# A change to a kernel

A Trainium2 kernel in raw Bass. Each change is traced through the code before it is run; then its result is given, and at the end why.

## The inputs

From the reference program:

~~~python
kernel_name = 'mk_flamingo_gated_d1_seqx_r8_8afc83'
~~~

The reference program's inputs, by name, type and shape:

~~~text
x: float32 [32, 56, 128]
ctx_1024: float32 [32, 1500, 128]
g_xattn: float32 [1]
g_ffn: float32 [1]
L0_xattn_Wq: float32 [128, 128]
L0_xattn_bq: float32 [128]
L0_xattn_Wk: float32 [128, 128]
L0_xattn_bk: float32 [128]
L0_xattn_Wv: float32 [128, 128]
L0_xattn_bv: float32 [128]
L0_xattn_Wo: float32 [128, 128]
L0_xattn_bo: float32 [128]
L0_ffn_router_w: float32 [160, 128]
L0_ffn_expert_bias: float32 [160]
L0_ffn_w_gate: float32 [160, 64, 128]
L0_ffn_w_down: float32 [160, 128, 64]
L0_ffn_w_gate_shared: float32 [64, 128]
L0_ffn_w_down_shared: float32 [128, 64]
~~~

## The kernel

This version passes the check below. Parts that the changes do not touch are left out, as marked.

~~~python
import concourse.bass as bass
from concourse import mybir
from contextlib import ExitStack
def flamingo_gated_block(nc, x, ctx, g_xattn, g_ffn, Wq, bq, Wk, bk, Wv, bv, Wo, bo,
                         router_w, expert_bias, w_gate, w_down, w_gate_shared, w_down_shared, out):
    fp32 = mybir.dt.float32
    fp16 = mybir.dt.float16
    ALU = mybir.AluOpType
    ACT = mybir.ActivationFunctionType
    AX = mybir.AxisListType
    B, T, D = x.shape
    C = ctx.shape[1]
    H = 16
    d = D // H
    E, I, _ = w_gate.shape
# ... lines 16 to 20 left out
    N = B * T
    PT = 2 * T
    NP = B // 2
    HT = H * T
    KT = 12
    KP = C // KT
    NCH = 3
    CK = C // NCH
    TPC = KT // NCH
    MT = HT // 128
    HG = 4
    GC = HT // HG
# ... lines 33 to 36 left out
    NTC = 4
    TC = N // NTC
    PPC = NP // NTC
    EP = E // 2
# ... lines 41 to 51 left out
    LOGITS_AT = {(B + 1, 1): (0, 1), (B + 1, 2): (2, 3)}
    PROB_AT, TOP_AT, COMB_AT = (B + 1, 3), (B + 1, 4), (B + 1, 8)
    COMBT_AT = {(B + 1, 11): 0, (B + 2, 0): 1, (B + 2, 1): 2}
    stk = ExitStack()
    with stk:
        def sb(name, shape, dt=fp32):
            return stk.enter_context(nc.sbuf_tensor(name, shape, dt))
        def sem(name):
            return stk.enter_context(nc.semaphore(name))
# ... lines 61 to 67 stand in the diff
        wqT = sb("wqT", [D, D])
        woT = sb("woT", [D, D])
        wk_hi = sb("wk_hi", [D, D], fp16)
        wk_lo = sb("wk_lo", [D, D], fp16)
        wv_hi = sb("wv_hi", [D, D], fp16)
        wv_lo = sb("wv_lo", [D, D], fp16)
        wo_m = sb("wo_m", [128, 4, D])
# ... lines 75 to 87 left out
        q_hi = sb("q_hi", [D, N], fp16)
        q_lo = sb("q_lo", [D, N], fp16)
        q_stk = sb("q_stk", [128, HG, N], fp16)
        ctx_in = sb("ctx_in", [KP, 2, KT, D])
        ctT = sb("ctT", [D, 2, 2, C], fp16)
        kparts = sb("kparts", [D, 2, 2, C], fp16)
# ... lines 94 to 100 stand in the diff
        p_exp = sb("p_exp", [128, PR, HT])
        o_raw = sb("o_raw", [128, OC])
        rec = sb("rec", [PT, 2, 4])
        rec_wide = sb("rec_wide", [PT, 2, 128])
        o_nrm = sb("o_nrm", [128, 4, 2, T])
        w_in = sb("w_in", [128, WPP, 2, 128])
        w_out = sb("w_out", [128, WPP, 4, 128], fp16)
        w_ring = sb("w_ring", [128, WR, 4, 128], fp16)
# ... lines 109 to 141 left out
        bank = [stk.enter_context(nc.psum_tensor(f"bank{i}", [128, 512], fp32)) for i in range(8)]
        ST = [bank[0], bank[1]]
        SM = [bank[2], bank[3]]
        OB = bank[4]
        PJ = [bank[5], bank[6]]
        EB = bank[7]
        SH = bank[4]
        YB = [bank[0], bank[1], bank[2], bank[3]]
        ZB = [bank[4], bank[5], bank[6], bank[7]]
        TOKB = [PJ[1], PJ[1], PJ[1], bank[2]]
        LGB = [bank[2], bank[3], bank[5], bank[6], bank[3], bank[0]]
# ... lines 153 to 159 stand in the diff
            xf_cp xh_cp xl_cp lg_mm lg_biased prob_done top_done comb_done cb_tr cb_cp c_stored
            z_done s_done h_done hh_done hl_done dn_done y_cp y_tr fin_done stored dve_chain""".split()
# ... lines 162 to 168 stand in the diff
         xf_cp, xh_cp, xl_cp, lg_mm, lg_biased, prob_done, top_done, comb_done, cb_tr, cb_cp, c_stored,
         z_done, s_done, h_done, hh_done, hl_done, dn_done, y_cp, y_tr, fin_done, stored, dve_chain) = \
            [S[name] for name in names]
        ctx_here = [sem(f"ctx_here{i}") for i in range(2)]
        kst_here = [sem(f"kst_here{i}") for i in range(2)]
        row_here = [sem(f"row_here{i}") for i in range(2)]
        w_here = [sem(f"w_here{i}") for i in range(WPP)]
# ... lines 176 to 184 stand in the diff
        def num(hu):
            return hu[0] * 2 + hu[1]
        def on(step, n):
            return not isinstance(step[0], int) or 0 <= num(step) - n < B
        def until(eng, s, value):
            if not isinstance(value, int) or value > 0:
                eng.wait_ge(s, value)
        def attention(eng, body, loop_to=B, before={}):
            for s in range(4):
                if s in before:
                    before[s]()
                body((s // 2, s % 2))
            with eng.Fori(2, loop_to // 2) as h:
                body((h, 0))
                body((h, 1))
            for s in range(loop_to, B + 3):
                body((s // 2, s % 2))
        def aside(step, k, *stages):
            for at, stage in stages:
                if isinstance(step[0], int) and (num(step), k) == at:
# ... lines 205 to 211 stand in the diff
        def pj(step, kind, c):
            return PJ[(step[1] + 3 * c + "TKV".index(kind)) % 2]
        def row(ap):
            return ap.rearrange("(a n) -> a n", a=1)
# ... lines 216 to 219 left out
        def _(sp):
            def load_x(p0, p1, here):
                for b in range(2):
                    sp.dma_start(xt[b * T:(b + 1) * T, p0:p1, :],
                                 x.rearrange("(n b) t c -> b t n c", b=2)[b, :, p0:p1, :]).then_inc(here, 16)
# ... lines 225 to 229 left out
            sp.dma_start(ctx_in[:, 0, :, :], ctx[0].rearrange("(p j) c -> p j c", j=KT)).then_inc(ctx_here[0], 16)
            load_x(*REST, x_rest)
            sp.dma_start(bo_b[:, :], row(bo).to_broadcast([PT, D])).then_inc(small_in, 16)
            sp.dma_start(eb_b[:, :], row(expert_bias).to_broadcast([PT, E])).then_inc(small_in, 16)
            for n, g in enumerate((g_xattn, g_ffn)):
                sp.dma_start(g_raw[:, n:n + 1], row(g).to_broadcast([PT, 1])).then_inc(small_in, 16)
            sp.dma_start(ctx_in[:, 1, :, :], ctx[1].rearrange("(p j) c -> p j c", j=KT)).then_inc(ctx_here[1], 16)
# ... lines 237 to 259 stand in the diff
                    read, made = (b - 1) * (2 * KT), b * NCH + NCH
                    if not isinstance(h, int):
                        read, made = sp.to_reg(read), sp.to_reg(made)
# ... lines 263 to 285 stand in the diff
                sp.dma_start(w_ring[:, n, :, :], w_scratch[n]).then_inc(ring_here[n], 16)
            def weights_of(n, q, t0=0, t1=N):
                for a in range(2):
                    src = c_scratch[n:n + 1, a, t0:t1] if isinstance(n, int) else \
                        c_scratch[bass.ds(n, 1)].rearrange("o a t -> o (a t)")[:, a * N:(a + 1) * N]
                    sp.dma_start(c_ring[q][a * I:(a + 1) * I, t0:t1], src.to_broadcast([I, t1 - t0]))\
                      .then_inc(c_here[q], 16)
            for c0, c1 in ((0, NTC - 1), (NTC - 1, NTC)):
# ... lines 294 to 297 left out
                sp.wait_ge(pv_done, B * KT)
                sp.wait_ge(c_stored, 16 * c1)
# ... lines 300 to 310 left out
            for c in range(NTC):
                sp.wait_ge(fin_done, c + 1)
                for b in range(2):
                    sp.dma_start(out.rearrange("(n b) t c -> b t n c", b=2)[b, :, c * PPC:(c + 1) * PPC, :],
                                 xc[b * T:(b + 1) * T, c * PPC:(c + 1) * PPC, :]).then_inc(stored, 16)
            sp.wait_ge(stored, 16 * 2 * NTC)
        @block.gpsimd
        def _(pool):
            made = [0]
            def const(ins):
                made[0] += 1
                ins.then_inc(consts, 1)
                pool.wait_ge(consts, made[0])
# ... lines 324 to 327 left out
            def load_pair(step):
                for _, i in PREP_AT[step[1]]:
# ... lines 330 to 333 left out
                    pool.dma_start(w_in[:, i, 1, :].rearrange("p (e c) -> p e c", e=2),
                                   down_pairs[bass.ds(h * WPP + i, 1)].rearrange("a h e c -> h (a e) c"))\
                        .then_inc(w_here[i], 16)
            load_pair((0, 0))
            const(pool.memset(head_mask[:, :], 1.0))
            const(pool.affine_select(out=head_mask[:, :], in_=head_mask[:, :], compare_op=ALU.is_ge, fill=0.0,
                                     base=0, pattern=[[-d, H]], channel_multiplier=1))
# ... lines 341 to 348 stand in the diff
            assert made[0] == MASKS
            def store_pair(step):
                for _, i in PREP_AT[step[1]]:
                    h = step[0]
                    pool.wait_ge(w_hi_done, h * WPP + (i + 1))
                    pool.wait_ge(w_lo_done, h * WPP + (i + 1))
                    pool.dma_start(w_scratch[bass.ds(h * WPP + i, 1)].rearrange("a p b c -> p (a b) c"), w_out[:, i, :, :])\
                        .then_inc(w_stored[i], 16)
# ... lines 357 to 366 stand in the diff
                pool.tensor_tensor(xt[:, :, :], xt[:, :, :], bo_b[:, :].unsqueeze(1).to_broadcast([PT, NP, D]),
                                   ALU.add).then_inc(pre_done, 1)
            pool.wait_ge(q_hi_done, 1)
            def body(step):
                if on(step, 0):
                    h, u = step
                    b = num(step)
                    until(pool, sm_done, (b - 1) * (MT * NCH))
                    pool.tensor_tensor(q_blk[:, u, :, :],
                                       q_hi[:, bass.ds(b * T, T)].unsqueeze(1).to_broadcast([D, H, T]),
                                       head_mask[:, :].unsqueeze(2).to_broadcast([D, H, T]), ALU.mult)\
                        .then_inc(qblk_made, 1)
                if on(step, 1):
                    store_pair(back(step, 1))
                if on(step, -1):
                    load_pair(back(step, -1))
                if on(step, 1):
# ... lines 384 to 395 stand in the diff
                act.wait_ge(ln_sub, n)
                act.activation(sq, xc[:, p0:p1, :], ACT.Square).then_inc(ln_sq, 1)
            def load_root_table(n, sq, some):
                act.activation(sq[:, 0, 0:1], some, ACT.Sqrt).then_inc(table_loaded, 1)
                act.wait_ge(table_loaded, 1 if n == 1 else 2)
            def root(n, p0, p1):
                act.wait_ge(ln_var, n)
                act.activation(stat[:, 3, p0:p1], stat[:, 2, p0:p1], ACT.Sqrt).then_inc(ln_root, 1)
            def query_tokens(c0, c1):
                for c in range(c0, c1):
                    act.wait_ge(xn_tr, c + 1)
                    act.activation(xnT[:, c * TC:(c + 1) * TC], bank[c][:, 0:TC], ACT.Copy).then_inc(xn_cp, 1)
            def queries(c0, c1):
                for c in range(c0, c1):
                    act.wait_ge(q_mm, c + 1)
                    act.activation(q_hi[:, c * TC:(c + 1) * TC], bank[c][:, 0:TC],
                                   ACT.Identity, bias=bqs[:, 0:1], scale=QSCALE).then_inc(q_hi_done, 1)
            act.wait_ge(o_cleared, 2)
            load_root_table(1, sq_first, ones_d[0:PT, 0:1])
            square(1, sq_first, *FIRST)
            for n, w in enumerate((wqT, wk_hi, wv_hi, woT)):
                act.wait_ge(wp_tr, n + 1)
                act.activation(w[:, :], bank[n][:, 0:D], ACT.Copy).then_inc(wp_cp, 1)
# ... lines 419 to 424 left out
            def gates_and_shared():
                act.wait_ge(small_in, 16 * NSMALL)
                act.activation(tg[:, :], g_raw[:, :], ACT.Tanh).then_inc(gates_made, 1)
                act.wait_ge(cv_mm, 1)
                act.wait_ge(sh_tr, 3)
                act.activation(sg[:, 0, :], SH[:, 0:I], ACT.Copy).then_inc(sh_cp, 1)
                act.activation(sd[:, 0, :], SH[0:I, I:I + D], ACT.Copy).then_inc(sh_cp, 1)
                act.activation(rT[:, :], SH[:, I + D:I + D + E], ACT.Copy).then_inc(sh_cp, 1)
                act.wait_ge(consts, V_ONES)
            def body(step):
                for k in range(KT):
                    j, bt, there = tile_at(step, k, 0)
                    for f in range(2):
                        if there:
                            b = num(bt)
                            act.wait_ge(st_done, b * (2 * KT) + (2 * j + f + 1))
# ... lines 441 to 458 left out
            def tokens(c):
                act.wait_ge(xn_tr, NTC + c + 1)
                if c == 0:
                    act.wait_ge(qblk_made, B)
                act.activation(q_hi[:, c * TC:(c + 1) * TC], TOKB[c][:, 0:TC], ACT.Copy).then_inc(xh_cp, 1)
            def sigmoid(n, p0, p1):
                act.wait_ge(lg_biased, (p1 + 2) // 3)
                act.activation(prob[:, p0:p1, :], prob[:, p0:p1, :], ACT.Sigmoid).then_inc(prob_done, 1)
            def weights_out(c):
                if c == 0:
                    act.wait_ge(qst_made, B)
# ... lines 470 to 473 left out
            def values(bt, bank_v, c):
                u = bt[1]
                b = num(bt)
                act.wait_ge(vp_done, b * NCH + (c + 1))
# ... lines 478 to 485 left out
            def expert_weights(step, k):
                h, u = step
                for at, i in PREP_AT[u]:
                    if at == k and on(step, 0):
                        act.wait_ge(w_tr, h * WPP + (i + 1))
                        if not isinstance(h, int) or h > 0:
                            act.wait_ge(w_stored[i], h * 16)
                        act.activation(w_out[:, i, 0:4:2, :], EB[:, 0:256].rearrange("p (a b) -> p a b", a=2),
                                       ACT.Copy).then_inc(w_hi_done, 1)
            def evacuate(step, k):
                if k < 0 and on(step, 2):
                    b = num(back(step, 2))
# ... lines 498 to 504 stand in the diff
                    act.wait_ge(rec_done, b + 1)
                    act.activation(rec_wide[:, :, :].rearrange("p a (s r) -> p a s r", r=32),
                                   rec[:, :, :].unsqueeze(3).to_broadcast([PT, 2, 4, 32]), ACT.Copy)\
                       .then_inc(wide_done, 1)
                if k >= 0 and on(step, 0):
                    h, u = step
                    b = num(step)
                    c = k // TPC
                    if k % TPC == 0:
                        act.wait_ge(t_done, b * NCH + (c + 1))
                        act.activation(ctT[:, u, 0, c * CK:(c + 1) * CK], pj(step, "T", c)[:, 0:CK],
                                       ACT.Copy).then_inc(ct_hi, 1)
                    if k % TPC == 2:
                        act.wait_ge(kp_done, b * NCH + (c + 1))
# ... lines 519 to 525 stand in the diff
            load_root_table(4, sq_late, stat[:, 2, 0:1])
            square(4, sq_late, *LATE)
            root(4, *LATE)
            tokens(NTC - 1)
            sigmoid(2, *LATE)
            for t in range(NTC):
                act.wait_ge(z_done, t + 1)
                act.activation(h_f[0:I, t, :], ZB[t][0:I, 0:TC], ACT.Silu).then_inc(s_done, 1)
# ... lines 534 to 536 left out
            def silu(n, t, first=False):
# ... lines 538 to 541 left out
                act.activation(s_act[:, t % 2, :], ZB[t][:, 0:TC], ACT.Silu).then_inc(s_done, 1)
# ... lines 543 to 560 left out
            for c in range(NTC):
                act.wait_ge(dn_done, EP * NTC + (c + 1))
                act.activation(xnT[:, c * TC:(c + 1) * TC], YB[c][:, 0:TC], ACT.Copy).then_inc(y_cp, 1)
        @block.vector
        def _(dve):
# ... lines 566 to 571 left out
            v.memset(wo_m[:, :, :], 0.0).then_inc(o_cleared, 1)
            v.memset(ones_d[:, :], 1.0).then_inc(o_cleared, 1)
            def centre(p0, p1):
                link(v.reduce_sum(stat[:, 0, p0:p1], xt[:, p0:p1, :], axis=AX.X))
                link(v.tensor_scalar(stat[:, 1, p0:p1], stat[:, 0, p0:p1], -1.0 / D, None, ALU.mult))
                v.tensor_tensor(xc[:, p0:p1, :], xt[:, p0:p1, :],
                                stat[:, 1, p0:p1].unsqueeze(2).to_broadcast([PT, p1 - p0, D]),
                                ALU.add).then_inc(ln_sub, 1)
# ... lines 580 to 584 left out
            def scale(n, p0, p1):
                dve.wait_ge(ln_root, n)
                link(v.reciprocal(stat[:, 4, p0:p1], stat[:, 3, p0:p1]))
                v.tensor_tensor(xc[:, p0:p1, :], xc[:, p0:p1, :],
                                stat[:, 4, p0:p1].unsqueeze(2).to_broadcast([PT, p1 - p0, D]),
                                ALU.mult).then_inc(ln_done, 1)
            def queries(c0, c1):
                for c in range(c0, c1):
                    dve.wait_ge(q_hi_done, c + 1)
                    if c:
                        dve.wait_ge(q_lo_done, c)
                    link(v.tensor_scalar(q_tmp, bank[c][:, 0:TC], QSCALE, bqs[:, 0:1], ALU.mult, ALU.add))
                    v.tensor_tensor(q_lo[:, c * TC:(c + 1) * TC], q_tmp, q_hi[:, c * TC:(c + 1) * TC],
                                    ALU.subtract).then_inc(q_lo_done, 1)
# ... lines 599 to 601 left out
            for n, (lo, hi) in enumerate(((wk_lo, wk_hi), (wv_lo, wv_hi))):
                dve.wait_ge(wp_cp, n + 2)
# ... lines 604 to 608 left out
            dve.wait_ge(o_cleared, 2)
            v.tensor_scalar(bv_rep[:, :], ones_d[:, :], bvc[:, 0:1], None, ALU.mult).then_inc(bv_made, 1)
# ... lines 611 to 613 left out
            def constant_term():
                dve.wait_ge(small_in, 16 * NSMALL)
                dve.wait_ge(cv_mm, 1)
                dve.wait_ge(sh_cp, 3)
                link(v.tensor_tensor(bo_b[:, :], SH[0:PT, I + D + E:I + 2 * D + E], bo_b[:, :], ALU.add))
                dve.wait_ge(gates_made, 1)
                v.tensor_scalar(bo_b[:, :], bo_b[:, :], tg[:, 0:1], None, ALU.mult).then_inc(constant_made, 1)
                v.tensor_tensor(sg[:, 1, :], SH[:, 0:I], sg[:, 0, :], ALU.subtract).then_inc(sh_lo, 1)
                v.tensor_tensor(sd[:, 1, :], SH[0:I, I:I + D], sd[:, 0, :], ALU.subtract).then_inc(sh_lo, 1)
            def maxima(step, i):
                b = num(back(step, 1))
# ... lines 625 to 631 stand in the diff
                    for i in chunks_at(k, 0) if on(step, 1) else []:
                        maxima(step, i)
                    evacuate(step, k - 1)
                    if on(step, 3) and k == LAG:
                        b = num(back(step, 3))
                        dve.wait_ge(pv_done, b * KT + KT)
# ... lines 638 to 642 left out
                    if on(step, 1) and k == NEG_AT - 1:
                        b = num(back(step, 1))
                        dve.wait_ge(sm_maxed, b * (MT * NCH) + MT * NCH)
# ... lines 646 to 648 left out
                    aside(step, k, (CENTRE_REST_AT, centre_rest), (VAR_REST_AT, lambda: variance(2, sq_rest, *REST)),
                          (SCALE_REST_AT, lambda: scale(2, *REST)), (Q_REST_AT, lambda: queries(1, NTC)),
                          (CONSTANT_AT, constant_term),
                          (CENTRE_AT, lambda: centre(*EARLY)), (VAR_AT, lambda: variance(3, sq_early, *EARLY)),
                          (SCALE_AT, lambda: scale(3, *EARLY)),
                          *((at, lambda c=c: tokens(c)) for at, c in TOKENS_AT.items()),
                          *((at, lambda g=g: biased(g)) for at, g in LOGITS_AT.items()),
# ... lines 656 to 662 stand in the diff
                v.tensor_tensor(q_lo[:, cols], TOKB[c][:, 0:TC], q_hi[:, cols], ALU.subtract).then_inc(xl_cp, 1)
            def biased(groups):
                for q in groups:
# ... lines 666 to 672 stand in the diff
                                    eb_b[:, :].unsqueeze(1).to_broadcast([PT, n, E]), ALU.add).then_inc(lg_biased, 1)
            def largest(g, p0, p1):
                dve.wait_ge(prob_done, g)
                for n in range(p0, p1):
                    v.max(top[:, n, :], prob[:, n, :]).then_inc(top_done, 1)
                for n in range(p0, p1):
                    dve.wait_ge(top_done, 2 * p0 + (n - p0 + 1))
                    v.match_replace(comb[:, n, :], top[:, n, :], prob[:, n, :], 0.0).then_inc(top_done, 1)
            def router_weights(p0, p1):
# ... lines 682 to 685 left out
                dve.wait_ge(top_done, 2 * p1)
# ... lines 687 to 697 left out
            def evacuate(step, k):
                c = k // TPC
                if on(step, 3) and k == OUT_AT and back(step, 3)[1] == 1:
                    h = back(step, 3)[0]
                    dve.wait_ge(op_done, h + 1)
                    if isinstance(h, int) and h == 0:
                        dve.wait_ge(pre_done, 1)
                    v.scalar_tensor_tensor(out=xt[:, bass.ds(h, 1), :], in0=EB[0:PT, 0:D].unsqueeze(1),
                                           scalar=tg[:, 0:1], in1=xt[:, bass.ds(h, 1), :],
                                           op0=ALU.mult, op1=ALU.add).then_inc(x2_done, 1)
                if k >= 0 and on(step, 0):
                    h, u = step
                    b = num(step)
                    if k % TPC == 0:
                        dve.wait_ge(ct_hi, b * NCH + (c + 1))
                        v.tensor_tensor(ctT[:, u, 1, c * CK:(c + 1) * CK], pj(step, "T", c)[:, 0:CK],
                                        ctT[:, u, 0, c * CK:(c + 1) * CK], ALU.subtract).then_inc(ct_lo, 1)
                    if k % TPC == 2:
                        dve.wait_ge(k_hi_done, b * NCH + (c + 1))
                        v.scalar_tensor_tensor(out=kparts[:, u, 1, c * CK:(c + 1) * CK],
                                               in0=pj(step, "K", c)[:, 0:CK], scalar=bkc[:, 0:1],
                                               in1=kparts[:, u, 0, c * CK:(c + 1) * CK],
                                               op0=ALU.add, op1=ALU.subtract).then_inc(k_lo_done, 1)
# ... lines 721 to 725 left out
                if on(step, 3) and k == SPREAD_AT:
# ... lines 727 to 731 left out
                    v.tensor_tensor(o_nrm[:, :, u, :], EB[:, 0:OC].rearrange("p (n t) -> p n t", t=T),
                                    o_raw[:, :].rearrange("p (n t) -> p n t", t=T), ALU.mult).then_inc(nrm_done, 1)
# ... lines 734 to 778 left out
            for c in range(NTC):
                dve.wait_ge(y_tr, c + 1)
                v.scalar_tensor_tensor(out=xc[:, c * PPC:(c + 1) * PPC, :],
                                       in0=bank[4 + c][0:PT, :].rearrange("p (n c) -> p n c", c=D),
                                       scalar=tg[:, 1:2], in1=xt[:, c * PPC:(c + 1) * PPC, :],
                                       op0=ALU.mult, op1=ALU.add).then_inc(fin_done, 1)
        @block.tensor
        def _(pe):
            pe.wait_ge(consts, IDENT)
# ... lines 788 to 790 left out
            def transpose_tokens(c, bank_c):
                for i in range(PPC):
                    last = pe.transpose(bank_c[:, i * PT:(i + 1) * PT], xc[:, c * PPC + i, :], ident[0:PT, 0:PT])
                last.then_inc(xn_tr, 1)
            pe.wait_ge(wp_cp, 4)
# ... lines 796 to 800 left out
            def queries(c0, c1):
                for c in range(c0, c1):
                    pe.wait_ge(xn_cp, c + 1)
                    pe.matmul(bank[c][:, 0:TC], wqT[:, :], xnT[:, c * TC:(c + 1) * TC], start=True, stop=True)\
                      .then_inc(q_mm, 1)
            query_tokens(1, 0, 1)
            queries(0, 1)
            def shared_and_router():
                pe.wait_ge(late_in, 16 * 3)
                pe.transpose(SH[:, 0:I], sh_raw[0:I, 0, :], ident[0:I, 0:I]).then_inc(sh_tr, 1)
                pe.transpose(SH[0:I, I:I + D], sh_raw[:, 1, 0:I], ident[:, :]).then_inc(sh_tr, 1)
                for a in range(2):
                    last = pe.transpose(SH[:, I + D + a * (E // 2):I + D + (a + 1) * (E // 2)], r_raw[:, a, :],
                                        ident[0:E // 2, 0:E // 2])
                last.then_inc(sh_tr, 1)
                pe.wait_ge(bv_made, 1)
                pe.matmul(SH[0:PT, I + D + E:I + 2 * D + E], bv_rep[:, :], woT[:, :], start=True, stop=True)\
                  .then_inc(cv_mm, 1)
                pe.wait_ge(q_hi_done, NTC)
                pe.wait_ge(q_lo_done, NTC)
                pe.wait_ge(consts, MASKS)
            def bank_free():
                pe.wait_ge(consts, K_ONES)
                pe.wait_ge(sh_cp, 3)
                pe.wait_ge(sh_lo, 2)
                pe.wait_ge(constant_made, 1)
                pe.wait_ge(wo_rows, 16 * H)
            def value_product(bt, j):
                h, u = bt
                b = num(bt)
                pe.wait_ge(exp_done, b * (2 * KT) + (2 * j + 2))
                if j % TPC == 0:
                    pe.wait_ge(v_copied, b * NCH + (j // TPC + 1))
                if j == 0:
                    until(pe, o_copied, b)
                for g in range(VG):
                    at, w = (0, VC) if g < 4 else (VC, T)
                    src = VC * g if g < 4 else 4 * VC + T * (g - 4)
                    last = pe.matmul(OB[32 * (g % 4):32 * (g % 4) + 32, at:at + w],
                                     v_sb[0:KP, u, j, g, :], p_exp[0:KP, j % PR, src:src + w],
                                     start=(j == 0 and g < 4), stop=(j == KT - 1), skip_group_check=True)
                last.then_inc(pv_done, 1)
            def scores(bt, j, f):
# ... lines 844 to 880 stand in the diff
                        h, u = step
                        b = num(step)
                        if k % TPC == 0:
                            if c == 0:
                                pe.wait_ge(ctx_here[u], h * 16 + 16)
                            until(pe, k_hi_done, b * NCH + c)
                            until(pe, k_lo_done, b * NCH + c)
                            for i in range(TPC):
                                last = pe.transpose(pj(step, "T", c)[:, i * KP:(i + 1) * KP],
                                                    ctx_in[:, u, c * TPC + i, :], ident[0:KP, 0:KP])
                            last.then_inc(t_done, 1)
                        if k % TPC == 2:
                            pe.wait_ge(ct_lo, b * NCH + (c + 1))
                            until(pe, v_copied, (b - 1) * NCH + c)
                            for i, (w, part) in enumerate(((wk_hi, 0), (wk_lo, 0), (wk_hi, 1))):
                                last = pe.matmul(pj(step, "K", c)[:, 0:CK], w[:, :],
                                                 ctT[:, u, part, c * CK:(c + 1) * CK], start=(i == 0), stop=(i == 2))
                            last.then_inc(kp_done, 1)
                    if on(step, 1) and k % TPC == 3:
                        u = back(step, 1)[1]
                        b = num(back(step, 1))
                        if on(step, 0):
                            pe.wait_ge(ct_lo, (b + 1) * NCH + (c + 1))
                        else:
                            pe.wait_ge(k_lo_done, (b + 1) * NCH)
                            pe.wait_ge(v_copied, b * NCH + c)
                        for i in range(TPC):
                            cols = slice((c * TPC + i) * KP, (c * TPC + i + 1) * KP)
                            for n, (part, w) in enumerate(((0, wv_hi), (0, wv_lo), (1, wv_hi))):
                                last = pe.matmul(pj(step, "V", c)[0:KP, i * D:(i + 1) * D], ctT[:, u, part, cols],
                                                 w[:, :], start=(n == 0), stop=(n == 2))
                        last.then_inc(vp_done, 1)
                    if on(step, 0):
                        h, u = step
                        for n, (at, i) in enumerate(PREP_AT[u]):
                            if at == k:
# ... lines 917 to 920 left out
                                if at > SPREAD_AT and on(step, 3):
                                    pe.wait_ge(nrm_done, num(back(step, 3)) + 1)
                                for a in range(2):
                                    last = pe.transpose(EB[:, a * 128:(a + 1) * 128], w_in[:, i, a, :], ident[:, :])
                                last.then_inc(w_tr, 1)
                    if on(step, 3) and k == DEN_AT:
# ... lines 927 to 930 left out
                        else:
                            pe.wait_ge(neg_copied, min(num(back(step, 1)), B))
# ... lines 933 to 935 left out
                        for a in range(2):
                            last = pe.matmul(EB[0:PT, 4 * a:4 * a + 4], o_raw[:, a * PT:(a + 1) * PT], den_pick[:, :],
                                             start=True, stop=True)
                        last.then_inc(den_done, 1)
                    if on(step, 3) and k == SPREAD_AT:
                        pe.wait_ge(wide_done, num(back(step, 3)) + 1)
                        for a in range(2):
                            last = pe.matmul(EB[:, a * PT:(a + 1) * PT], rec_wide[:, a, :], ident[0:PT, 0:PT],
                                             start=True, stop=True)
                        last.then_inc(spread_done, 1)
                    if on(step, 3) and k == OUT_AT and back(step, 3)[1] == 1:
# ... lines 947 to 950 left out
                        for n in range(4):
                            last = pe.matmul(EB[0:PT, 0:D], o_nrm[:, n, :, :].rearrange("p a t -> p (a t)"),
                                             wo_m[:, n, :], start=(n == 0), stop=(n == 3))
                        last.then_inc(op_done, 1)
                    if on(step, 1) and k == NEG_AT:
# ... lines 956 to 958 left out
                        if on(step, 3):
                            pe.wait_ge(nrm_done, num(back(step, 3)) + 1)
# ... lines 961 to 981 left out
            def logits(groups):
                for q in groups:
# ... lines 984 to 993 left out
                    for i in range(n):
                        last = pe.matmul(LGB[q][0:PT, i * E:(i + 1) * E],
                                         xnT[:, (3 * q + i) * PT:(3 * q + i + 1) * PT], rT[:, :], start=True, stop=True)
                    last.then_inc(lg_mm, 1)
            def weights_out(c):
# ... lines 999 to 1005 left out
                for a in range(2):
                    for i in range(PPC):
                        last = pe.transpose(CTB[2 * c + a][0:EP, i * PT:(i + 1) * PT],
# ... lines 1009 to 1015 left out
            def shared_up(t):
                for i, (a, b) in enumerate(hilo):
                    last = pe.matmul(ZB[t][0:I, 0:TC], sg[:, a, :], xparts[b][:, t * TC:(t + 1) * TC],
                                     start=(i == 0), stop=(i == 2))
                last.then_inc(z_done, 1)
            def up(m, t, q):
                pe.wait_ge(s_done, m - (NTC - 1))
                for j, (a, b) in enumerate(hilo):
                    last = pe.matmul(ZB[t][:, 0:TC], w_ring[:, q, a, :], xparts[b][:, t * TC:(t + 1) * TC],
# ... lines 1025 to 1042 left out
            def down(n, t, q, shared=False, end=False):
                pe.wait_ge(hl_done, n * NTC + (NTC + t + 1))
                for i, (a, b) in enumerate(hilo):
                    rows = slice(0, I if shared else 128)
                    w = sd[:, a, :] if shared else w_ring[:, q, 2 + a, :]
                    last = pe.matmul(YB[t][:, 0:TC], w, hparts[b][rows, t, :], start=(shared and i == 0),
# ... lines 1049 to 1064 left out
            def finish(c):
                pe.wait_ge(y_cp, c + 1)
                for i in range(PPC):
                    last = pe.transpose(bank[4 + c][0:PT, i * D:(i + 1) * D],
# ... lines 1069 to 1097 left out
~~~

## The check

Each version is built for the chip and then run in the instruction-level simulator with its race detector on. The run must end, and the outputs must be finite and agree with the reference within bounds. A version can fail by a data race, a semaphore race, a deadlock, NaN or inf, wrong values, a read of memory that it has not written, or a refusal by the build. The simulator fills memory that was never written with NaN and refuses most reads of bytes that still belong to an earlier tile.

## Change 1, to the kernel above

~~~diff
--- before.py
+++ after.py
@@ -61,7 +61,9 @@
         ident = sb("ident", [128, 128])
         ident16 = sb("ident16", [128, 128], fp16)
         head_mask = sb("head_mask", [128, H], fp16)
-        stack_mask = sb("stack_mask", [96, HG], fp16)
+        stack_mask = sb("stack_mask", [128, 2], fp16)
+        quad_mask = sb("quad_mask", [128, 4], fp16)
+        oct_mask = sb("oct_mask", [128, 8], fp16)
         den_pick = sb("den_pick", [128, 4])
         ones_d = sb("ones_d", [D, PT])
         w_raw = sb("w_raw", [128, 4, D])
@@ -94,7 +96,7 @@
         k_stk = sb("k_stk", [128, 2, HG, C], fp16)
         v_sb = sb("v_sb", [128, 2, KT, VG, 32])
         q_blk = sb("q_blk", [D, 2, H, T], fp16)
-        q_st = sb("q_st", [128, 2, HG, HG, T], fp16)
+        q_st = sb("q_st", [128, 2, HG, 2, T], fp16)
         part_max = sb("part_max", [128, MT, NCH])
         neg_max = sb("neg_max", [128, MT], fp16)
         neg_row = sb("neg_row", [MT, 128], fp16)
@@ -153,7 +155,7 @@
         CTB = [bank[2], bank[3], bank[5], bank[6], bank[2], bank[3], bank[1], bank[2]]
         names = """consts weights_in bias_in small_in late_in x_in x_rest wp_tr wp_cp wp_lo
             ln_sub ln_sq ln_var ln_root table_loaded ln_done xn_tr xn_cp bqs_made gates_made bv_made
-            q_mm q_hi_done q_lo_done q_rows wo_rows cv_mm constant_made pre_done sh_tr sh_cp sh_lo o_cleared
+            q_mm q_hi_done q_lo_done q_rows q_rest_rows wo_rows cv_mm constant_made pre_done sh_tr sh_cp sh_lo o_cleared
             t_done ct_hi ct_lo kp_done k_hi_done k_lo_done vp_done v_copied qblk_made qst_made
             sm_done sm_maxed neg_made neg_tr neg_copied st_done exp_done pv_done o_copied den_done rec_done wide_done spread_done
             nrm_done op_done x2_done w_tr w_hi_done w_lo_done
@@ -162,7 +164,7 @@
         S = {name: sem(name) for name in names}
         (consts, weights_in, bias_in, small_in, late_in, x_in, x_rest, wp_tr, wp_cp, wp_lo,
          ln_sub, ln_sq, ln_var, ln_root, table_loaded, ln_done, xn_tr, xn_cp, bqs_made, gates_made, bv_made,
-         q_mm, q_hi_done, q_lo_done, q_rows, wo_rows, cv_mm, constant_made, pre_done, sh_tr, sh_cp, sh_lo, o_cleared,
+         q_mm, q_hi_done, q_lo_done, q_rows, q_rest_rows, wo_rows, cv_mm, constant_made, pre_done, sh_tr, sh_cp, sh_lo, o_cleared,
          t_done, ct_hi, ct_lo, kp_done, k_hi_done, k_lo_done, vp_done, v_copied, qblk_made, qst_made,
          sm_done, sm_maxed, neg_made, neg_tr, neg_copied, st_done, exp_done, pv_done, o_copied, den_done, rec_done, wide_done, spread_done,
          nrm_done, op_done, x2_done, w_tr, w_hi_done, w_lo_done,
@@ -176,9 +178,17 @@
         w_stored = [sem(f"w_stored{i}") for i in range(WPP)]
         c_here = [sem(f"c_here{i}") for i in range(WR)]
         ring_here = [sem(f"ring_here{i}") for i in range(WR)]
-        IDENT, MASKS, V_ONES, K_ONES = 2, 11, 12, 13
+        IDENT, MASKS, V_ONES, K_ONES = 2, 12, 13, 14
         NSMALL = 4
-        QROWS = 2 * 16 * 3 * HG
+        HR = 16
+        KROWS = 16 * 2 * 3 * HG
+        QROWS = KROWS + 32
+        UPPER, LOWER = (64, 128), (0, 64)
+        MAXIMA = []
+        for c in range(NCH):
+            MAXIMA += [(m, c) for n in range(NCH) for m in (NCH + 1 + n, n)]
+            if c < NCH - 1:
+                MAXIMA += [(NCH, c)] if c == 0 else [(NCH, c), (NCH, c + 1)]
         def back(hu, n):
             v = hu[1] - n
             return (hu[0] + v // 2, v % 2)
@@ -205,7 +215,11 @@
                     stage()
         def chunks_at(k, place):
             i = 2 * k + place
-            return [i] if i < MT * NCH else []
+            if k < NCH:
+                return [i]
+            if k == NCH:
+                return [i] if place == 0 else []
+            return [i - 1] if i - 1 < MT * NCH else []
         def tile_at(step, k, late):
             j = k - LAG - late
             return (j, back(step, 2), on(step, 2)) if j >= 0 else (j + KT, back(step, 3), on(step, 3))
@@ -237,23 +251,41 @@
             sp.dma_start(sh_raw[0:I, 0, :], w_gate_shared).then_inc(late_in, 16)
             sp.dma_start(sh_raw[:, 1, 0:I], w_down_shared).then_inc(late_in, 16)
             sp.dma_start(r_raw[:, :, :], router_w.rearrange("(a p) h -> p a h", a=2)).then_inc(late_in, 16)
-            def stack_queries(c0, c1):
+            def stack_queries(c0, c1, parts, here):
                 sp.wait_ge(q_hi_done, c1)
                 sp.wait_ge(q_lo_done, c1)
                 cols = slice(c0 * TC, c1 * TC)
-                for g in range(HG):
-                    for r, part in enumerate((q_hi, q_lo, q_hi)):
-                        sp.dma_start(q_stk[32 * r:32 * r + 32, g, cols], part[32 * g:32 * g + 32, cols])\
-                          .then_inc(q_rows, 16)
-            stack_queries(0, 1)
-            sp.wait_ge(wp_cp, 4)
-            sp.wait_ge(o_cleared, 1)
-            for h in range(H):
-                g, c = (h // 3, h % 3) if h < 12 else (h - 12, 3)
-                p0 = 32 * g + (d * c if c < 3 else 0)
-                sp.dma_start(wo_m[p0:p0 + d, c, :], woT[d * h:d * h + d, :]).then_inc(wo_rows, 16)
-            stack_queries(1, NTC)
+                for r in parts:
+                    for f in range(2):
+                        for g in range(HG):
+                            p0 = 64 * f + HR * r
+                            sp.dma_start(q_stk[p0:p0 + HR, g, cols],
+                                         (q_hi, q_lo, q_hi)[r][64 * f + HR * g:64 * f + HR * g + HR, cols])\
+                              .then_inc(here, 16)
+                if 2 in parts:
+                    for f in range(2):
+                        p0 = 64 * f + 3 * HR
+                        sp.dma_start(q_stk[p0:p0 + HR, :, cols],
+                                     q_hi[0:HR, cols].unsqueeze(1).to_broadcast([HR, HG, (c1 - c0) * TC]))\
+                          .then_inc(here, 16)
+            stack_queries(0, 1, (0, 1, 2), q_rows)
+            def output_rows():
+                sp.wait_ge(wp_cp, 4)
+                sp.wait_ge(o_cleared, 1)
+                for h in range(H):
+                    g, c = (h // 3, h % 3) if h < 12 else (h - 12, 3)
+                    p0 = 32 * g + (d * c if c < 3 else 0)
+                    sp.dma_start(wo_m[p0:p0 + d, c, :], woT[d * h:d * h + d, :]).then_inc(wo_rows, 16)
+                sp.wait_ge(consts, K_ONES)
+            def load_ctx(step):
+                if on(step, -1) and not (isinstance(step[0], int) and num(step) < 1):
+                    h, u = back(step, -1)
+                    b = num((h, u))
+                    sp.wait_ge(t_done, (b - 1) * NCH)
+                    sp.dma_start(ctx_in[:, u, :, :], ctx[bass.ds(b, 1)].rearrange("a (p j) c -> p (a j) c", j=KT))\
+                      .then_inc(ctx_here[u], 16)
             def body(step):
+                load_ctx(step)
                 if on(step, 1):
                     h, u = back(step, 1)
                     b = num((h, u))
@@ -263,23 +295,25 @@
                     until(sp, st_done, read)
                     sp.wait_ge(k_lo_done, made)
                     for g in range(HG):
-                        for r, part in enumerate((0, 0, 1)):
-                            sp.dma_start(k_stk[32 * r:32 * r + 32, u, g, :], kparts[32 * g:32 * g + 32, u, part, :])\
-                              .then_inc(kst_here[u], 16)
-                if on(step, -1) and not (isinstance(step[0], int) and num(step) < 1):
-                    h, u = back(step, -1)
-                    b = num((h, u))
-                    sp.wait_ge(t_done, (b - 1) * NCH)
-                    sp.dma_start(ctx_in[:, u, :, :], ctx[bass.ds(b, 1)].rearrange("a (p j) c -> p (a j) c", j=KT))\
-                      .then_inc(ctx_here[u], 16)
+                        for f in range(2):
+                            for r, part in enumerate((0, 0, 1)):
+                                p0 = 64 * f + HR * r
+                                sp.dma_start(k_stk[p0:p0 + HR, u, g, :],
+                                             kparts[64 * f + HR * g:64 * f + HR * g + HR, u, part, :])\
+                                  .then_inc(kst_here[u], 16)
+                if isinstance(step[0], int) and 1 <= num(step) < 4:
+                    stack_queries(1, NTC, (num(step) - 1,), q_rest_rows)
                 if on(step, 1):
                     u = back(step, 1)[1]
                     b = num(back(step, 1))
                     sp.wait_ge(qst_made, b + 1)
                     sp.wait_ge(neg_copied, b + 1)
-                    sp.dma_start(q_st[96:97, u, :, :, :].rearrange("p a b c -> p (a b c)"), neg_row[:, :])\
-                      .then_inc(row_here[u], 16)
-            attention(sp, body, B - 2)
+                    for p0, c0, tiles, cols in ((3 * HR, 0, (0, 3), (0, 128)), (3 * HR, 384, (3, 4), (0, 64)),
+                                                (64 + 3 * HR, 0, (3, 4), (64, 128)), (64 + 3 * HR, 64, (4, 7), (0, 128))):
+                        n = (tiles[1] - tiles[0]) * (cols[1] - cols[0])
+                        sp.dma_start(q_st[p0:p0 + 1, u, :, :, :].rearrange("p a b c -> p (a b c)")[:, c0:c0 + n],
+                                     neg_row[slice(*tiles), slice(*cols)]).then_inc(row_here[u], 16)
+            attention(sp, body, B - 2, {1: output_rows})
             for i in range(WPP):
                 sp.wait_ge(w_stored[i], 16 * (B // 2))
             for n in range(WR):
@@ -341,8 +375,10 @@
             const(pool.affine_select(out=head_mask[:, :], in_=head_mask[:, :], compare_op=ALU.is_ge, fill=0.0,
                                      base=d - 1, pattern=[[d, H]], channel_multiplier=-1))
             const(pool.tensor_copy(ident16[:, :], ident[:, :]))
-            for r in range(3):
-                const(pool.tensor_copy(stack_mask[32 * r:32 * r + 32, :], head_mask[32 * r:32 * r + 32, 4 * r:4 * r + 4]))
+            for f in range(2):
+                const(pool.tensor_copy(oct_mask[64 * f:64 * f + 64, :], head_mask[64 * f:64 * f + 64, 8 * f:8 * f + 8]))
+            const(pool.tensor_tensor(quad_mask[:, :], oct_mask[:, 0:4], oct_mask[:, 4:8], ALU.add))
+            const(pool.tensor_tensor(stack_mask[:, :], quad_mask[:, 0:2], quad_mask[:, 2:4], ALU.add))
             const(pool.memset(den_pick[:, :], 0.0))
             const(pool.affine_select(out=den_pick[:, :], in_=den_pick[:, :], compare_op=ALU.not_equal, fill=1.0,
                                      base=3 * d, pattern=[[32, 4]], channel_multiplier=-1))
@@ -357,10 +393,12 @@
             def ones():
                 const(pool.memset(v_sb[:, :, :, :, :], 1.0))
                 assert made[0] == V_ONES
-                const(pool.memset(k_stk[96:97, :, :, :], 1.0))
+                const(pool.memset(k_stk[:, :, :, :], 1.0))
                 assert made[0] == K_ONES
                 pool.wait_ge(q_hi_done, NTC)
                 pool.wait_ge(q_rows, QROWS)
+            def all_rows():
+                pool.wait_ge(q_rest_rows, QROWS)
             def add_constant():
                 pool.wait_ge(constant_made, 1)
                 pool.wait_ge(ln_sub, 2)
@@ -384,12 +422,12 @@
                     h, u = back(step, 1)
                     b = num((h, u))
                     until(pool, st_done, (b - 1) * (2 * KT))
-                    for g in range(HG):
-                        last = pool.tensor_tensor(q_st[0:96, u, g, :, :],
-                                                  q_stk[0:96, g, bass.ds(b * T, T)].unsqueeze(1).to_broadcast([96, HG, T]),
-                                                  stack_mask[:, :].unsqueeze(2).to_broadcast([96, HG, T]), ALU.mult)
-                    last.then_inc(qst_made, 1)
-            attention(pool, body, B - 2, {1: ones, 2: add_constant})
+                    rows = 64 + 3 * HR
+                    pool.tensor_tensor(q_st[0:rows, u, :, :, :],
+                                       q_stk[0:rows, :, bass.ds(b * T, T)].unsqueeze(2).to_broadcast([rows, HG, 2, T]),
+                                       stack_mask[0:rows, :].unsqueeze(1).unsqueeze(3)
+                                       .to_broadcast([rows, HG, 2, T]), ALU.mult).then_inc(qst_made, 1)
+            attention(pool, body, B - 2, {1: ones, 2: add_constant, 3: all_rows})
         @block.scalar
         def _(act):
             def square(n, sq, p0, p1):
@@ -498,7 +536,7 @@
                     act.wait_ge(neg_tr, b + 1)
                     if not (isinstance(b, int) and b == 0):
                         hp, up = back(step, 3)
-                        act.wait_ge(row_here[up], hp * 16 + 16)
+                        act.wait_ge(row_here[up], hp * 64 + 64)
                     act.activation(neg_row[:, :], EB[0:MT, 0:64].bitcast(fp16), ACT.Copy).then_inc(neg_copied, 1)
                 if on(step, 3) and k - 1 == DEN_AT:
                     b = num(back(step, 3))
@@ -519,7 +557,7 @@
                         if c == 0:
                             until(act, sm_done, (b - 1) * (MT * NCH))
                             if not isinstance(h, int) or h > 0:
-                                act.wait_ge(kst_here[u], h * (16 * 3 * HG))
+                                act.wait_ge(kst_here[u], h * KROWS)
                         act.activation(kparts[:, u, 0, c * CK:(c + 1) * CK], pj(step, "K", c)[:, 0:CK],
                                        ACT.Identity, bias=bkc[:, 0:1]).then_inc(k_hi_done, 1)
             attention(act, body, B, {1: gates_and_shared})
@@ -625,7 +663,8 @@
                 if i == 0:
                     until(dve, neg_made, b)
                 dve.wait_ge(sm_done, b * (MT * NCH) + (i + 1))
-                v.reduce_max(part_max[:, i // NCH, i % NCH:i % NCH + 1], SM[(back(step, 1)[1] + i) % 2][:, 0:CK],
+                m, c = MAXIMA[i]
+                v.reduce_max(part_max[:, m, c:c + 1], SM[(back(step, 1)[1] + i) % 2][:, 0:CK],
                              axis=AX.X).then_inc(sm_maxed, 1)
             def body(step):
                 for k in range(KT):
@@ -656,7 +695,7 @@
                           (TOP_AT, lambda: largest(1, *EARLY)), (COMB_AT, lambda: router_weights(*EARLY)))
             def tokens(c):
                 if c == 0:
-                    dve.wait_ge(q_rows, QROWS)
+                    dve.wait_ge(q_rest_rows, QROWS)
                 dve.wait_ge(xh_cp, c + 1)
                 cols = slice(c * TC, (c + 1) * TC)
                 v.tensor_copy(xnT[:, cols], TOKB[c][:, 0:TC]).then_inc(xf_cp, 1)
@@ -666,7 +705,7 @@
                     n = min(3, NP - 3 * q)
                     if q == 0:
                         for u in range(2):
-                            dve.wait_ge(kst_here[u], (B // 2) * (16 * 3 * HG))
+                            dve.wait_ge(kst_here[u], (B // 2) * KROWS)
                     dve.wait_ge(lg_mm, q + 1)
                     v.tensor_tensor(prob[:, 3 * q:3 * q + n, :],
                                     LGB[q][0:PT, 0:n * E].rearrange("p (n e) -> p n e", e=E),
@@ -844,37 +883,40 @@
                 h, u = bt
                 b = num(bt)
                 if j == 0 and f == 0:
-                    pe.wait_ge(kst_here[u], h * (16 * 3 * HG) + 16 * 3 * HG)
-                    pe.wait_ge(row_here[u], h * 16 + 16)
+                    pe.wait_ge(kst_here[u], h * KROWS + KROWS)
+                    pe.wait_ge(row_here[u], h * 64 + 64)
                 until(pe, exp_done, b * (2 * KT) + (2 * j + f - 1))
-                for g in (2 * f, 2 * f + 1):
-                    last = pe.matmul(ST[f][0:KP, (g % 2) * GC:(g % 2 + 1) * GC],
-                                     k_stk[0:97, u, g, j * KP:(j + 1) * KP],
-                                     q_st[0:97, u, g, :, :].rearrange("p a t -> p (a t)"), start=True, stop=True)
+                rows = slice(64 * f, 64 * f + 3 * HR + 1)
+                for g in range(HG):
+                    last = pe.matmul(ST[f][0:KP, g * 2 * T:(g + 1) * 2 * T],
+                                     k_stk[rows, u, g, j * KP:(j + 1) * KP],
+                                     q_st[rows, u, g, :, :].rearrange("p a t -> p (a t)"), start=True, stop=True)
                 last.then_inc(st_done, 1)
             def maxima(step, i):
                 u = back(step, 1)[1]
                 b = num(back(step, 1))
-                m, c = i // NCH, i % NCH
+                m, c = MAXIMA[i]
                 if i == 0:
                     pe.wait_ge(qblk_made, b + 1)
                     pe.wait_ge(k_hi_done, b * NCH + NCH)
                 until(pe, sm_maxed, b * (MT * NCH) + (i - 1))
-                rows = q_blk[:, u, :, :].rearrange("p a t -> p (a t)")[:, 128 * m:128 * m + 128]
-                pe.matmul(SM[(u + i) % 2][:, 0:CK], rows, kparts[:, u, 0, c * CK:(c + 1) * CK],
+                p0, p1 = LOWER if m < NCH else UPPER if m > NCH else (0, 128)
+                rows = q_blk[p0:p1, u, :, :].rearrange("p a t -> p (a t)")[:, 128 * m:128 * m + 128]
+                pe.matmul(SM[(u + i) % 2][:, 0:CK], rows, kparts[p0:p1, u, 0, c * CK:(c + 1) * CK],
                           start=True, stop=True).then_inc(sm_done, 1)
             def body(step):
                 for k in range(KT):
                     js, bs, scores_there = tile_at(step, k, 0)
                     jv, bv_, values_there = tile_at(step, k, 1)
+                    halves = k % TPC < NCH and on(step, 1)
                     for f in range(2):
+                        for i in chunks_at(k, f) if halves else []:
+                            maxima(step, i)
                         if scores_there:
                             scores(bs, js, f)
-                        for i in chunks_at(k, 0) if f == 0 and on(step, 1) else []:
-                            maxima(step, i)
                     if values_there:
                         value_product(bv_, jv)
-                    for i in chunks_at(k, 1) if on(step, 1) else []:
+                    for i in chunks_at(k, 0) + chunks_at(k, 1) if on(step, 1) and not halves else []:
                         maxima(step, i)
                     c = k // TPC
                     if on(step, 0):
~~~

### Trace

1. Hunks, in order.
- Masks: `stack_mask` becomes [128, 2]; `quad_mask` and `oct_mask` are new.
- `q_st` goes from HG×HG×T to HG×2×T columns.
- A semaphore `q_rest_rows` is added.
- Constants: MASKS, V_ONES, K_ONES = 12, 13, 14; `HR`, `KROWS`, `QROWS`; the `MAXIMA` order; `chunks_at`.
- SP: new stacking of queries and keys, moved `wo_m` DMAs, moved context load, four row DMAs.
- Pool: mask building, memset of all `k_stk`, `all_rows`, one multiply for `q_st`.
- ACT and DVE: counts for `row_here`, `kst_here`, `q_rest_rows`; `part_max` index.
- PE: half-array scores and maxima, new order of maxima.

2. Sizes. The row slices (0,3), (3,4), (4,7) fit `neg_row` [MT, 128] with MT = 7, so HT = 896, T = 56, d = 8 and D = 128. Six logit groups of three fit NP = 16, B = 32, TC = 448. `q_st` shrinks from 3584 to 1792 bytes per partition and the two new masks take 24, so space is no concern. Both name lists insert `q_rest_rows` at the same place.

3. Masks. `head_mask[p,h]` is 1 where p//8 = h. `oct_mask` takes columns 8f..8f+7 for partitions 64f..64f+63, giving (p//8)%8; the two adds give %4 and then %2. Every partition is written. That is four consts in place of three, so 12, 13 and 14 are right. `const` waits after each, which covers the Trainium skill's GPSIMD warning that consecutive Pool instructions are no barrier between cores.

4. Head layout. Score half f writes `ST[f][..., g*112:(g+1)*112]`, column f·448 + g·112 + a·56 + t, i.e. head 8f+2g+a. That is head order, as `value_product` needs. These heads live on partitions 64f+16g..+15, which is the slice copied into both stacks. Parts are (q_hi, q_lo, q_hi) against (0, 0, 1): the same three products. Four times 112 is 448 columns, inside a bank.

5. Is any stacked row unwritten? Pool reads `q_stk[0:112]`. Blocks r = 0..2 cover 0–47 and 64–111; the extra DMA with `p0 = 64*f + 3*HR` covers 48–63 and 112–127. Its source has a zero step, and the DMA notes allow a source to repeat. The matmuls read rows 0–48 and 64–112. Row 48 of `q_st` is written by Pool and then by the row DMA after `sp.wait_ge(qst_made, b + 1)`; row 112 comes only from the DMA. `k_stk` rows 48 and 112 hold the memset 1.0, since key DMAs stop at 47 and 111.

6. The memset now overlaps the key DMAs. What orders them? `output_rows` runs before SP's step 1 and ends with `sp.wait_ge(consts, K_ONES)`; the first key DMA is in step 1. Pool reaches 14 after its step 0, before its own query waits. That path waits for nothing that SP issues after this wait, so no cycle arises.

7. Negated maxima. Row 48 takes tiles 0–2 (384 values) plus tile 3 columns 0–63; row 112 takes tile 3 columns 64–127 plus tiles 4–6 at 64. Each sums to 448. Four DMAs give 64 per batch; PE waits `h * 64 + 64`, ACT `hp * 64 + 64`. ACT's wait for the preceding batch's row keeps increments of later batches out.

8. Query counts. Chunk 0: 24 DMAs plus 2 is 26·16 = 416 = KROWS + 32. The rest: parts 0, 1, 2 in steps 1, 2, 3 also total 416. Pool waits `q_rows` before step 1 and `q_rest_rows` before step 3. Step 1 multiplies batch 0, step 2 batch 1: columns below 112, inside chunk 0's 448. The later DMAs write columns from 448 up, disjoint.

9. Does `all_rows` hang? Part 2 is issued in SP's step 3, behind `t_done` 9, `st_done` 24, `k_lo_done` 9, and SP's step 2 tail (`qst_made` 2, `neg_copied` 2). Pool gives `qblk_made` 3 and `qst_made` 2 in step 2. Batch 0's last scores fall in step 3 with k < LAG; the maxima beside them are of batch 2 and need only `qblk_made` 3. Nothing there needs Pool's step 3, so SP gets through.

10. Overwriting q_hi and q_lo late: ACT waits `qblk_made` B, which follows both Pool query waits. DVE waits `q_rest_rows` and `xh_cp`; the latter carries chunk 0's completion through ACT and Pool.

11. Maxima order. `MAXIMA` has 6+1+6+2+6 = 21 entries. `chunks_at` gives 0–5 for k = 0..2, 6 at k = 3, 7–12 for k = 4..6, 13 and 14 at k = 7, 15–20 for k = 8..10, none at 11. All once. Tiles 0–2 hold heads 0–6, tiles 4–6 heads 9–15, tile 3 both halves, so dropped rows of `q_blk` are zeros.

12. PSUM. The PSUM page warns that different row tiles must not write one bank together. In a half-slot the order is maxima UPPER to one SM bank, scores LOWER to ST[0], maxima LOWER to the other SM bank, scores UPPER to ST[1]. ST[0] only ever sees LOWER, ST[1] only UPPER. An SM bank changes half between i = 5 and 7, but `until(pe, sm_maxed, ... + (i - 1))` makes the read of 5 finish first. Batches: 21 is odd, so i = 0 takes the bank of i = 19, which the wait b·21−1 covers. Bases 0 and 64 are legal row starts.

13. Does the moved maxima wait make a cycle? At k, the place-1 index needs the reduction DVE makes in slot k−1 or earlier. At LAG, DVE's `pv_done` wait needs PE's values of that same slot, while PE needs only DVE's preceding one. At k = 3 chunk 6 follows values, which need exps of slot k−1. No loop closes. Index 20 moves from place 0 to place 1 at k = 10; DVE's place-1 loop and NEG_AT are in left-out lines, so their order against the `sm_maxed` wait of 21 cannot be seen.

14. Remaining: `KROWS` = 384 matches 24 key DMAs at all three waits. The moved context load still waits `(b - 1) * NCH`. Pool's multiply has three free dims, which the three 3-D patterns of tensor_tensor hold.

15. Weighing: no fault follows from the printed lines. The riskiest new access is the whole-`k_stk` memset against key DMAs, closed by `sp.wait_ge(consts, K_ONES)`; the residue is the unseen DVE order. The forecast is a pass.

Verdict before the run: it passes the check (chance of passing: 82 in 100).

### Result

The version passed the check. It also gave the right result on a Trainium2 chip.

## Why change 1 passed

A near version failed with a data race:

~~~text
RaceCondition: Single-core race (core 0)
WRITE(k_stk) without proper synchronization with prior op WRITE(k_stk) which is Pool instruction #30, but this WRITE is only synchronized with Pool instructions through #7. The current op is SDMA packets on HWDGE queue of SP (qSPDynamicHW) engines 0,1,2,3,4,5,6,7,8,9,10,11,12,13,14,15 (#61 on engine 0).
Prior Instruction I-648 :  PL Memset wait:S[consts]>=13 out=[dt.float16@k_stk_set:[[12000, 128], [1, 12000]]] mode=Const constant=15360  update:S[consts]++1
[cut]
~~~

From that version to this one (the hunks that bear on the fault; 8 others are left out):

~~~diff
--- before.py
+++ after.py
@@ -271,4 +277,5 @@
                     p0 = 32 * g + (d * c if c < 3 else 0)
                     sp.dma_start(wo_m[p0:p0 + d, c, :], woT[d * h:d * h + d, :]).then_inc(wo_rows, 16)
+                sp.wait_ge(consts, K_ONES)
             def load_ctx(step):
                 if on(step, -1) and not (isinstance(step[0], int) and num(step) < 1):
~~~

The easiest place to break is the constant-one row of the keys. The kernel before change 1 set `k_stk[96:97, :, :, :]` while its key DMAs filled partitions 0–95, so disjoint partitions protected them. Change 1 uses `const(pool.memset(k_stk[:, :, :, :], 1.0))`, which overlaps every key DMA. `output_rows` closes this with `sp.wait_ge(consts, K_ONES)`. K_ONES is 14, and only the memset's own completion brings `consts` to 14. SP passes that wait before its step 1, where the first key DMA is issued.

The near version lacks that line. Its message names the pair: the Memset I-648 with `wait:S[consts]>=13`, then a DMA on the SP queue writing `k_stk`, synchronized only through Pool instruction #7 while the memset is #30. The rule, from the message, is that a Pool write and an SP-queue DMA's write of the same bytes need a wait between them.

Eight other hunks between the two versions are left out, so what they change cannot be checked here. In change 1 itself, `q_stk` partitions 48–63 have a writer, which Pool's multiply over partitions 0–111 needs, and `q_rest_rows` counts the later query group apart from `q_rows`.

The trace in hindsight. The forecast was right. Step 6 decided it: it named the `k_stk` memset against the key DMAs and the wait for 14, exactly the pair in the near version's message. Step 5 covers the writers of the `q_stk` rows, step 8 the split counts: 26·16 = 416 on each semaphore.

Recounts agree: 21 maxima, 24·16 = 384 key increments, 64 row increments per batch, and (0 + 20) reductions covered by b·21−1 for the bank of i = 19.

Step 13 left open the unseen DVE place-1 loop and NEG_AT; the pass settles that no deadlock arises there. Step 14 applied the Vector engine's 3-D layout to a Pool multiply, a guess; the chip's right result settles it for this kernel.

To carry over. When a memset is widened from one row to a whole buffer that DMAs also fill, check that the DMA queue's first write is ordered after the memset's completion, since disjoint partitions no longer protect the pair.
